# A change to a kernel

A Trainium2 kernel in raw Bass. Each change is traced through the code before it is run; then its result is given, and at the end why.

## The inputs

The reference program's inputs, by name, type and shape:

~~~text
x: float32 [32, 128, 512]
ctx_2048: float32 [32, 128, 512]
L0_attn_Wq: float32 [512, 512]
L0_attn_Wk: float32 [512, 512]
L0_attn_Wv: float32 [512, 512]
L0_attn_Wo: float32 [512, 512]
L0_xattn_gamma: float32 []
L0_ffn_w1: float32 [2048, 512]
L0_ffn_b1: float32 [2048]
L0_ffn_ln_g: float32 [2048]
L0_ffn_ln_b: float32 [2048]
L0_ffn_w2: float32 [512, 2048]
L0_ffn_b2: float32 [512]
~~~

## The kernel

This version passes the check below. Parts that the changes do not touch are left out, as marked.

~~~python
from contextlib import ExitStack
import concourse.bass as bass
import numpy as np
from concourse import mybir
F32 = mybir.dt.float32
F32R = mybir.dt.float32r
BF16 = mybir.dt.bfloat16
ALU = mybir.AluOpType
ACT = mybir.ActivationFunctionType
AX = mybir.AxisListType
P = 128
S = 128
D = 512
KC = D // P
NH = 16
DH = D // NH
HPC = P // DH
XH = 8
XD = S // XH
F = 2048
# ... lines 21 to 23 left out
PARTS = 2
# ... lines 25 to 28 left out
HALF = P // 2
# ... lines 30 to 32 left out
def later(b):
    return not (isinstance(b, int) and b == 0)
def pipeline(eng, NB, depth, step, also=None):
    for t in range(depth + 1):
        step(t, lambda k: k <= t)
        if also:
            also(t)
    with eng.Fori(depth + 1, NB) as t:
        step(t, lambda k: True)
    for t in range(NB, NB + depth):
        step(t, lambda k: t - k < NB)
def self_attention(nc, NB, t_in, scratch):
    with ExitStack() as ctx:
        def sb(name, shape, dt=F32):
            return ctx.enter_context(nc.sbuf_tensor("a_" + name, shape, dt))
        def sem(name):
            return ctx.enter_context(nc.semaphore("a_" + name))
        stage = [sb(f"stage{n}", [P, KC, D]) for n in range(4)]
        w_hi = sb("w_hi", [P, KC, 3 * D], F32R)
        w_lo = sb("w_lo", [P, KC, 3 * D], F32R)
        wo_hi = sb("wo_hi", [P, KC, D], F32R)
        wo_lo = sb("wo_lo", [P, KC, D], F32R)
        ident = sb("ident", [P, P])
        ident_b = sb("ident_b", [P, P], BF16)
        mask4 = sb("mask4", [P, HPC, P], BF16)
        cos = sb("cos", [P, DH])
        sin = sb("sin", [P, DH])
        xT = sb("xT", [P, D])
        xT_hi = sb("xT_hi", [P, KC, P], F32R)
        xT_lo = sb("xT_lo", [P, KC, P], F32R)
        x = sb("x", [P, D])
        q_raw = sb("q_raw", [P, D])
        q_sin = sb("q_sin", [P, D])
        q_rot = sb("q_rot", [P, D])
# ... lines 67 to 80 stand in the diff
        bn = sb("bn", [P, 6])
        mv = sb("mv", [P, 2])
        vare = sb("vare", [P, 1])
        neg_half = sb("neg_half", [P, 1])
        rstd = sb("rstd", [P, 1])
        x1 = sb("x1", [P, D])
        x1_part = sb("x1_part", [P, PARTS, D], F32R)
# ... lines 88 to 94 stand in the diff
        w_lo_done = sem("w_lo_done")
        pool_const = sem("pool_const")
        xT_ld = sem("xT_ld")
        x_ld = sem("x_ld")
        c_ld = sem("c_ld")
        x1_st = sem("x1_st")
        part_st = sem("part_st")
# ... lines 102 to 124 stand in the diff
        out_done = sem("out_done")
        sum_done = sem("sum_done")
        stat_done = sem("stat_done")
        rstd_done = sem("rstd_done")
        x1_done = sem("x1_done")
        x1_split = sem("x1_split")
        c_split = sem("c_split")
        pool_passed = sem("pool_passed")
        dve_passed = sem("dve_passed")
        CONSTS = 4 + HPC
        block = ctx.enter_context(nc.Block())
        @block.sync
        def _(sp):
            def load_weight(n, w):
                sp.dma_start(stage[n][:, :, :], t_in[w]).then_inc(w_ld[n], 16)
            def step(t, on):
# ... lines 141 to 149 left out
                if on(2):
                    b = t - 2
                    if later(b):
                        sp.wait_ge(sum_done, b)
                    sp.dma_start(x[:, :], rows(t_in["x"], b)).then_inc(x_ld, 16)
                    sp.wait_ge(c_split, 2 * b + 2)
                    for j in range(PARTS):
                        dst = scratch["c_part"][bass.ds(b * PARTS * P + j * P, P), :]
                        sp.dma_start(dst.rearrange("(d h) q -> h d q", h=XH), c_part[:, j, :].bitcast(F32)).then_inc(
                            cpart_st, 16)
                if on(3):
# ... lines 161 to 186 stand in the diff
            sp.wait_ge(cpart_st, 16 * PARTS * NB)
        @block.gpsimd
        def _(pool):
            pool.memset(neg_half[:, :], -0.5).then_inc(pool_const, 1)
            def copy(out, in_):
                pool.sem_inc(pool_passed, 1)
                return pool.tensor_scalar(out, in_, 1.0, 0.0, ALU.mult, ALU.add)
# ... lines 194 to 200 stand in the diff
                                   xT_hi[:, :, :].bitcast(F32), ALU.subtract).then_inc(xT_split, 1)
# ... lines 202 to 208 stand in the diff
                for e in range(2):
                    pool.tensor_tensor(s3[:, :, e:DH:2], q3[:, :, 1 - e:DH:2],
                                       sin[:, e:DH:2].unsqueeze(1).broadcast_to([P, NH, DH // 2]),
                                       ALU.mult).then_inc(q_rope, 1)
                pool.tensor_tensor(r3, q3, cos[:, :].unsqueeze(1).broadcast_to([P, NH, DH]),
                                   ALU.mult).then_inc(q_rope, 1)
                pool.wait_ge(q_rope, 4 * b + 3)
                pool.tensor_tensor(q_rot[:, :], q_rot[:, :], q_sin[:, :], ALU.add).then_inc(q_rope, 1)
            def split2(src, part, s, b):
                copy(part[:, 0, :], src).then_inc(s, 1)
                pool.wait_ge(s, 2 * b + 1)
                pool.tensor_tensor(part[:, 1, :], src, part[:, 0, :].bitcast(F32), ALU.subtract).then_inc(s, 1)
            def power(b):
                pool.wait_ge(stat_done, 3 * b + 3)
                if later(b):
                    pool.wait_ge(x1_done, b)
                pool.tensor_tensor(rstd[:, :], vare[:, :], neg_half[:, :], ALU.pow).then_inc(rstd_done, 1)
            def split_x1(b):
                pool.wait_ge(x1_done, b + 1)
                if later(b):
                    pool.wait_ge(part_st, 16 * PARTS * b)
                split2(x1[:, :], x1_part, x1_split, b)
            def split_ctx(b):
                pool.wait_ge(c_ld, 16 * b + 16)
                if later(b):
# ... lines 234 to 330 stand in the diff
                for e in range(2):
                    dve.tensor_tensor(s3[:, :, e:DH:2], k3[:, :, 1 - e:DH:2],
                                      sin[:, e:DH:2].unsqueeze(1).broadcast_to([P, NH, DH // 2]),
# ... lines 334 to 362 stand in the diff
                dve.wait_ge(stat_done, 3 * b + 1)
                dve.sem_inc(dve_passed, 1)
                dve.bn_aggr(mv[:, :], bn[:, :]).then_inc(stat_done, 1)
                dve.wait_ge(stat_done, 3 * b + 2)
                dve.tensor_scalar(vare[:, :], mv[:, 1:2], EPS, None, ALU.add).then_inc(stat_done, 1)
            def norm_x1(b):
                dve.wait_ge(rstd_done, b + 1)
                if later(b):
                    dve.wait_ge(x1_st, 16 * b)
# ... lines 372 to 419 stand in the diff
            pipeline(dve, NB, 2, step)
        @block.tensor
        def _(pe):
            def triple(out, a_hi, a_lo, b_hi, b_lo):
                n = 0
                for a, b in ((a_hi, b_hi), (a_hi, b_lo), (a_lo, b_hi)):
                    for c in range(KC):
                        last = pe.matmul(out, a[:, c, :], b[:, c, :], start=(n == 0), stop=(n == 3 * KC - 1))
# ... lines 428 to 533 stand in the diff
    UNITS = XH * KC
    STEPS = XH
    def half(e, n=ROWS):
        return slice(HALF * e, HALF * e + n)
    def bank_of(k):
        return k % 3
    with ExitStack() as ctx:
        def sb(name, shape, dt=F32):
            return ctx.enter_context(nc.sbuf_tensor("b_" + name, shape, dt))
        def sem(name):
            return ctx.enter_context(nc.semaphore("b_" + name))
        xs = [[sb(f"xs{p}{g}", [P, 2, D], F32R) for g in range(2)] for p in range(2)]
        cs = [[sb(f"cs{p}{g}", [P, 2, D], F32R) for g in range(2)] for p in range(2)]
        ident = sb("ident", [P, P])
        cT_in = sb("cT_in", [P, KC, S])
        vT = [sb(f"vT{p}", [P, KC, XH, 2 * XD]) for p in range(2)]
        prob = [sb(f"prob{i}", [P, D]) for i in range(8)]
        smax = [sb(f"smax{g}", [P, 2, 2, KC]) for g in range(2)]
        neg_max = [sb(f"neg_max{g}", [XG * KC, P]) for g in range(2)]
        max_part = [sb(f"max_part{g}", [XG * KC, PARTS, P], F32R) for g in range(2)]
        heads = [sb(f"heads{g}", [P, D]) for g in range(2)]
        den = sb("den", [P, XH * D // P])
        rcp = sb("rcp", [P, XH * D // P])
        gamma = sb("gamma", [P, 1])
        rden = sb("rden", [P, XH * D // P])
# ... lines 559 to 566 left out
        score_done = sem("score_done")
        exp_done = sem("exp_done")
        max_score = sem("max_score")
        max_done = sem("max_done")
# ... lines 571 to 574 left out
        av_done = sem("av_done")
# ... lines 576 to 578 left out
        rden_done = sem("rden_done")
# ... lines 580 to 590 left out
        def pairs(eng, pair):
            pair(0, True, False)
            if NB > 4:
                with eng.Fori(1, NB // 2 - 1) as s:
# ... lines 595 to 597 left out
        def _(sp):
            def load_stacks(s, p, g):
                b = 2 * s + p
                def part_rows(src, e, part, n):
                    rows_of = src[bass.ds(b * (PARTS * P) + part * P, n * P), :].rearrange(
                        "(r h) q -> r h q", h=XH)
                    return rows_of[:, XG * g + 2 * e:XG * g + 2 * e + 2, :]
                for e in range(2):
                    for band, part, n in X_BANDS:
                        at = HALF * e + XD * band
                        sp.dma_start(xs[p][g][at:at + n * XD, :, :].bitcast(F32),
                                     part_rows(scratch["x_part"], e, part, n)).then_inc(stack_ld[p][g], 16)
                    for band, part, n in C_BANDS:
                        at = HALF * e + XD * band
                        sp.dma_start(cs[p][g][at:at + n * XD, :, :].bitcast(F32),
# ... lines 613 to 619 left out
            def load_den(b):
                for g in range(2):
                    sp.wait_ge(heads_st[g], 16 * b + 16)
                    src = scratch["heads"][bass.ds(b * (2 * P) + g * P, P), :].rearrange(
                        "(h r) q -> h r q", r=2 * XD)[:, XD, :]
                    sp.dma_start(den[64 * g:64 * (g + 1), :], src).then_inc(den_ld, 16)
            def store_rden(b):
                sp.wait_ge(rden_done, 2 * b + 3)
                sp.dma_start(scratch["rden"][bass.ds(b * P, P), :], rden[:, :]).then_inc(rden_st, 16)
            sp.wait_ge(ones_done, 2)
            load_stacks(0, 0, 0)
            sp.dma_start(ident[:, :], t_in["ident"]).then_inc(const_ld, 16)
# ... lines 632 to 638 left out
            def load_weights(m, c):
                cols = slice(c * F, (c + 1) * F)
                sp.dma_start(ffn_stage[m][:, cols], t_in[("w1T", "w2T")[m]][:, cols]).then_inc(ffn_ld[m], 16)
            def step(s, p, first, last, load, weights=((), ())):
# ... lines 643 to 649 left out
                if load:
                    sp.wait_ge(score_done, PAIRS * t + PAIRS // 2)
# ... lines 652 to 657 left out
                if load:
                    sp.wait_ge(score_done, PAIRS * t + PAIRS)
# ... lines 660 to 678 left out
        def _(pool):
# ... lines 680 to 689 left out
            def values(s, p, first=False):
                b = 2 * s + p
                pool.wait_ge(cT_ld, 16 * b + 16)
                if not first:
                    pool.wait_ge(av_done, STEPS * (b - 1))
                pool.sem_inc(pool_passed, 1)
                pool.tensor_scalar(vT[p][:, :, :, 0:XD], cT_in[:, :, :].rearrange("p c (h d) -> p c h d", h=XH),
                                   1.0, 0.0, ALU.mult, ALU.add).then_inc(vT_done, 1)
            def store_max(s, p, g, first=False):
                at = 4 * (2 * s + p) + 2 * g
# ... lines 700 to 704 left out
                pool.tensor_scalar(max_part[g][:, 0, :], neg_max[g][:, :], 1.0, 0.0, ALU.mult, ALU.add).then_inc(
                    part_done, 1)
                pool.wait_ge(part_done, at + 1)
                pool.tensor_tensor(max_part[g][:, 1, :], neg_max[g][:, :], max_part[g][:, 0, :].bitcast(F32),
                                   ALU.subtract).then_inc(part_done, 1)
                pool.wait_ge(part_done, at + 2)
# ... lines 711 to 716 left out
            values(0, 0, first=True)
            store_max(0, 0, 0, first=True)
            def step(s, p, first, last):
                store_max(s, p, 1, first=first)
                if not last:
                    values(*after(s, p), first=first)
# ... lines 723 to 728 left out
        def _(act):
            def copy_heads(b, g, first=False):
                act.wait_ge(av_done, STEPS * b + KC * (g + 1))
                if not first:
                    act.wait_ge(heads_st[g], 16 * b)
                act.activation(heads[g][:, :], av_ps[:, :], ACT.Copy).then_inc(heads_done, 1)
            def evict_max(b, g, first=False):
# ... lines 736 to 738 left out
                act.activation(neg_max[g][:, :], m_ps[0][0:XG * KC, 0, 0:P], ACT.Copy).then_inc(neg_done, 1)
            def step(t, first, second=False, last=False):
                for n in range(STEPS):
                    for j in range(XG):
                        k = XG * n + j
                        if j % 2 == 0:
                            act.wait_ge(score_done, PAIRS * t + k // 2 + 1)
                        if j == 0 and not (first and n < 2):
                            act.wait_ge(av_done, STEPS * t + n - 1)
                        act.activation(prob[k % 8][:, :], e_ps[bank_of(k)][:, :], ACT.Exp, scale=0.25).then_inc(
                            exp_done, 1)
# ... lines 750 to 764 left out
        def _(dve):
            def pair_max(b, u):
# ... lines 767 to 769 left out
                dve.tensor_reduce(smax[g][:, :, j, qc], m_ps[u % 2][:, :, :], AX.X, ALU.max,
                                  negate=True).then_inc(max_done, 1)
            def reciprocals(b, first=False):
                dve.wait_ge(den_ld, 32 * b + 32)
                dve.reciprocal(rcp[:, :], den[:, :]).then_inc(rden_done, 1)
                dve.wait_ge(rden_done, 2 * b + 2)
                if not first:
                    dve.wait_ge(rden_st, 16 * b)
                dve.tensor_scalar(rden[:, :], rcp[:, :], gamma[:, 0:1], None, ALU.mult).then_inc(rden_done, 1)
            dve.memset(rcp[:, :], 0.0).then_inc(rden_done, 1)
            dve.wait_ge(rden_done, 1)
# ... lines 781 to 783 left out
            def step(s, p, first, second, last):
                t = 2 * s + p
                for n in range(STEPS):
# ... lines 787 to 791 left out
                    if last and n in (0, STEPS - 1):
                        m = min(n, 1)
                        dve.wait_ge(ffn_ld[m], 16 * KC)
                        for c in range(KC):
                            dve.tensor_reduce(ffn_abs[:, m, c:c + 1], ffn_stage[m][:, c * F:(c + 1) * F], AX.X,
                                              ALU.add, apply_absolute_value=True).then_inc(ffn_sums, 1)
# ... lines 798 to 804 left out
        def _(pe):
            def max_unit(s, p, u, first=False, after_mt=None):
# ... lines 807 to 811 left out
                if not (first and u < 2):
                    pe.wait_ge(max_done, PAIRS * b + u - 1)
# ... lines 814 to 819 left out
            def transpose_max(s, p, g, beside):
                pe.wait_ge(max_done, beside)
                pe.transpose(m_ps[0][0:XG * KC, 0, 0:P], smax[g][:, :, :, :].rearrange("p e b c -> p (e b c)"),
                             ident[:, :]).then_inc(mt_done, 1)
            def products(s, p, n, first=False):
                b = 2 * s + p
                g, lc = divmod(n, KC)
                pe.wait_ge(exp_done, UNITS * b + XG * n + XG)
# ... lines 828 to 831 left out
                for h in range(XG):
                    e, j = divmod(h, 2)
                    last = pe.matmul(av_ps[2 * XD * h:2 * XD * (h + 1), :], vT[p][:, lc, XG * g + h, :],
                                     prob[(XG * n + 2 * j + e) % 8][:, :], start=(lc == 0), stop=(lc == KC - 1))
                last.then_inc(av_done, 1)
            def score_unit(s, p, u, first):
# ... lines 838 to 842 left out
                if u >= 1:
                    pe.wait_ge(exp_done, UNITS * t + 2 * u - 1)
                elif not first:
                    pe.wait_ge(exp_done, UNITS * t)
# ... lines 847 to 849 left out
                last.then_inc(score_done, 1)
# ... lines 851 to 878 left out
def feed_forward(nc, NB, t_in, scratch, stage, w_abs, out):
    N1 = F // D
    B1_ROWS = 3
    LAG = 4
    with ExitStack() as ctx:
        def sb(name, shape, dt=F32):
            return ctx.enter_context(nc.sbuf_tensor("c_" + name, shape, dt))
        def sem(name):
            return ctx.enter_context(nc.semaphore("c_" + name))
# ... lines 888 to 893 left out
        ident = sb("ident", [P, P])
        ident_b = sb("ident_b", [P, P], BF16)
# ... lines 896 to 904 left out
        rden = sb("rden", [P, D])
# ... lines 906 to 1025 left out
        def _(sp):
            for c, d in ((ones[:, :], t_in["ones"]), (ident_b[:, :], t_in["ident_b"]), (ident[:, :], t_in["ident"])):
                sp.dma_start(c, d).then_inc(const_ld, 16)
            sp.dma_start(b1_in[:, :], t_in["b1"].unsqueeze(0)).then_inc(b1_ld, 16)
# ... lines 1030 to 1036 left out
            def step(t, on):
                if on(0):
                    if later(t):
                        sp.wait_ge(x2_sum_done, t)
                    src = scratch["heads"][bass.ds(t * (2 * P), 2 * P), :].rearrange(
                        "(h r) q -> h r q", r=2 * XD)[:, 0:XD, :]
                    sp.dma_start(head[:, :], src).then_inc(up_ld, 16)
                    src = scratch["rden"][bass.ds(t * XH, XH), :].unsqueeze(1).broadcast_to([XH, XD, D])
                    sp.dma_start(rden[:, :], src).then_inc(up_ld, 16)
# ... lines 1046 to 1058 left out
            pipeline(sp, NB, 8, step, also=vectors)
# ... lines 1060 to 1062 left out
        def _(pool):
# ... lines 1064 to 1067 left out
            pool.tensor_scalar(b1_rows[0:1, :], b1_in[:, :], 1.0, 0.0, ALU.mult, ALU.add).then_inc(b1_split, 1)
            pool.wait_ge(b1_split, 1)
            pool.tensor_tensor(b1_lo[:, :], b1_in[:, :], b1_rows[0:1, :].bitcast(F32), ALU.subtract).then_inc(b1_split, 1)
            def unshift(m, c):
                dst = (w1 if m == 0 else w2)[:, :, :].rearrange("p a b -> p (a b)")
                pool.wait_ge(w_clipped, KC * m + c + 1)
                pool.tensor_scalar(dst[:, c * F:(c + 1) * F], stage[m][:, c * F:(c + 1) * F], 1.0, -ROUND,
                                   ALU.mult, ALU.add).then_inc(w_done, 1)
            def x2_var(b):
                pool.wait_ge(up_stat, 2 * b + 2)
                pool.sem_inc(pool_passed, 1)
                pool.tensor_scalar(up_var[:, :], up_mv[:, 1:2], 1.0, EPS, ALU.mult, ALU.add).then_inc(up_var_done, 1)
# ... lines 1080 to 1084 left out
            def x2_ratio(b):
                pool.wait_ge(up_rstd_done, b + 1)
                pool.sem_inc(pool_passed, 1)
                pool.tensor_scalar(up_ratio[:, :], up_mv[:, 1:2], up_rstd[:, 0:1], up_rstd[:, 0:1], ALU.mult,
                                   ALU.mult).then_inc(up_ratio_done, 1)
            def x2_mean_square(b):
                pool.wait_ge(up_ratio_done, b + 1)
                pool.sem_inc(pool_passed, 1)
                pool.tensor_scalar(up_ms[:, :], up_ratio[:, :], 1.0, EPS, ALU.mult, ALU.add).then_inc(up_ms_done, 1)
# ... lines 1094 to 1098 left out
            def scale_heads(b):
# ... lines 1100 to 1102 left out
                pool.tensor_tensor(x2_head[:, :], head[:, :], rden[:, :], ALU.mult).then_inc(heads_scaled, 1)
            def mid_variance(b):
                pool.wait_ge(mid_ss_done, b + 1)
                pool.sem_inc(pool_passed, 1)
                pool.tensor_scalar(mid_var[:, :], mid_ss[:, :], 1.0 / F, EPS, ALU.mult, ALU.add).then_inc(
# ... lines 1108 to 1113 left out
            def undo_scale(b):
                pool.wait_ge(up_scales, 4 * b + 4)
                pool.sem_inc(pool_passed, 1)
                pool.tensor_scalar(up_undq[:, :], up_inv[:, :], w_scale[:, 0:1], 127.0, ALU.mult, ALU.mult).then_inc(
# ... lines 1118 to 1122 left out
                pool.tensor_scalar(up_undq_part[:, 0:2], up_undq[:, 0:1].broadcast_to([P, 2]), 1.0, 0.0, ALU.mult,
                                   ALU.add).then_inc(undq_done, 1)
                pool.wait_ge(undq_done, 3 * b + 2)
                pool.tensor_tensor(up_undq_part[:, 2:3], up_undq[:, :], up_undq_part[:, 0:1].bitcast(F32),
                                   ALU.subtract).then_inc(undq_done, 1)
            def take_scale(b, new=True):
# ... lines 1129 to 1133 left out
                pool.tensor_scalar(up_dq_move[:, 0:LAG - 1], up_dq[:, 0:LAG - 1], 1.0, 0.0, ALU.mult, ALU.add).then_inc(
# ... lines 1135 to 1210 left out
        def _(act):
            act.wait_ge(pool_const, 3)
            def scale(m, c):
# ... lines 1214 to 1216 left out
                act.activation(part, part, ACT.Identity, bias=magic[:, 0:1],
                               scale=w_scale[:, m:m + 1]).then_inc(w_scaled, 1)
            def h_square(b):
# ... lines 1220 to 1222 left out
                act.activation(square[:, :], h_act[:, :], ACT.Square, bias=mid_neg[:, 0:1],
                               accum_out=mid_ss[:, 0:1]).then_inc(mid_ss_done, 1)
# ... lines 1225 to 1238 left out
            def silu(b):
# ... lines 1240 to 1244 left out
                act.activation(h_act[:, :], h_ps[:, :, :].rearrange("p n d -> p (n d)"), ACT.Silu,
                               scale=up_dq[:, LAG - 1:LAG]).then_inc(silu_done, 1)
# ... lines 1247 to 1256 left out
            def round_h(b):
                act.wait_ge(dn_scales, 3 * b + 3)
                act.activation(h_ln[:, :], h_ln[:, :], ACT.Identity, bias=magic[:, 0:1],
                               scale=dn_q[:, 0:1]).then_inc(rounded, 1)
# ... lines 1261 to 1459 left out
        def _(pe):
# ... lines 1461 to 1464 left out
            def transpose_h(b, g):
# ... lines 1466 to 1468 left out
                for c in range(8):
                    at = (8 * g + c) * P
# ... lines 1471 to 1514 left out
def decoder_layer(nc, NB, t_in, out):
# ... lines 1516 to 1522 left out
    rden = dram("scratch_rden", [NB * XH, D])
# ... lines 1524 to 1545 left out
def kernel(**inputs):
# ... lines 1547 to 1550 left out
    NB = x.shape[0]
# ... lines 1552 to 1574 left out
~~~

## The check

Each version is built for the chip and then run in the instruction-level simulator with its race detector on. The run must end, and the outputs must be finite and agree with the reference within bounds. A version can fail by a data race, a semaphore race, a deadlock, NaN or inf, wrong values, a read of memory that it has not written, or a refusal by the build. The simulator fills memory that was never written with NaN and refuses most reads of bytes that still belong to an earlier tile. The race detector takes semaphore waits and drains, with what follows from them, as order. Queue order serves between TensorE's matmuls and transposes, except in the row-tile case below; on another engine it does not order a compute instruction's write after an earlier compute instruction's read, whatever the distance. It also counts as data races, when nothing orders them, two engines on one PSUM bank and 32-partition quadrant, reads included; two matmuls from different row tiles of one tiling mode into one bank and quadrant; and two Pool instructions in which different Q7 cores both read or both write the same 16 partitions, the cores being counted from each operand's start partition. A wait on an engine's compute instruction covers its earlier compute instructions. Most reads of SBUF or PSUM bytes last written under another tensor's name are refused, padding included.

## Change 1, to the kernel above

~~~diff
--- before.py
+++ after.py
@@ -67,14 +67,16 @@
         k_sin = sb("k_sin", [P, D])
         k_cos = sb("k_cos", [P, D])
         k_rot = sb("k_rot", [P, D])
-        v1 = sb("v1", [P, NH, DH + 1])
+        v = sb("v", [P, KC, HPC, DH])
         qT = sb("qT", [P, KC, P])
-        kT = sb("kT", [P, KC, HPC, P])
-        smax = sb("smax", [P, NH])
-        prob = sb("prob", [P, NH, P])
-        probT = sb("probT", [P, NH, P])
-        rden = sb("rden", [P, NH])
-        o = sb("o", [P, NH, DH])
+        kT = sb("kT", [P, KC, P])
+        neg_max = sb("neg_max", [P, HPC, KC])
+        prob = sb("prob", [P, HPC, KC, P])
+        probT = sb("probT", [P, HPC, KC, P])
+        den = sb("den", [P, HPC, KC])
+        rden = sb("rden", [P, KC, HPC])
+        rdenT = sb("rdenT", [P, KC, P])
+        oT = sb("oT", [P, KC, P])
         oT_hi = sb("oT_hi", [P, KC, P], F32R)
         oT_lo = sb("oT_lo", [P, KC, P], F32R)
         x1_sum = sb("x1_sum", [P, D])
@@ -88,7 +90,7 @@
         c_in = sb("c_in", [P, D])
         c_part = sb("c_part", [P, PARTS, D], F32R)
         bank = [ctx.enter_context(nc.psum_tensor(f"a_bank{i}", [P, D], F32)) for i in range(8)]
-        v_ps, q_ps, k_ps, o_ps = bank[4], bank[5], bank[6], bank[7]
+        s_ps, (v_ps, q_ps, k_ps, o_ps) = bank[:4], bank[4:]
         w_ld = [sem(f"w_ld{n}") for n in range(4)]
         const_ld = sem("const_ld")
         w_hi_done = sem("w_hi_done")
@@ -102,23 +104,27 @@
         cpart_st = sem("cpart_st")
         xT_hi_done = sem("xT_hi_done")
         xT_split = sem("xT_split")
-        proj_done = sem("proj_done")
+        q_proj = sem("q_proj")
+        k_proj = sem("k_proj")
+        v_proj = sem("v_proj")
         q_raw_done = sem("q_raw_done")
         v_done = sem("v_done")
         q_rope = sem("q_rope")
         k_rope = sem("k_rope")
-        tr_done = sem("tr_done")
-        trT_done = sem("trT_done")
-        score_done = sem("score_done")
-        smax_done = sem("smax_done")
-        sub_done = sem("sub_done")
+        q_tr = sem("q_tr")
+        k_tr = sem("k_tr")
+        qT_done = sem("qT_done")
+        kT_done = sem("kT_done")
+        score_done = [sem(f"score_done{j}") for j in range(HPC)]
+        max_done = sem("max_done")
         exp_done = sem("exp_done")
-        pT_done = sem("pT_done")
+        prob_tr = sem("prob_tr")
         pT_act = sem("pT_act")
         pT_dve = sem("pT_dve")
+        rden_done = sem("rden_done")
+        spread_done = sem("spread_done")
+        rdenT_done = sem("rdenT_done")
         av_done = sem("av_done")
-        rden_done = sem("rden_done")
-        o_done = sem("o_done")
         oT_done = sem("oT_done")
         oT_hi_done = sem("oT_hi_done")
         oT_lo_done = sem("oT_lo_done")
@@ -161,26 +167,28 @@
                     b = t - 3
                     sp.wait_ge(x1_done, b + 1)
                     sp.dma_start(rows(scratch["x1"], b), x1[:, :]).then_inc(x1_st, 16)
+                if on(4):
+                    b = t - 4
                     sp.wait_ge(x1_split, 2 * b + 2)
                     for j in range(PARTS):
                         dst = scratch["x_part"][bass.ds(b * PARTS * P + j * P, P), :]
                         sp.dma_start(dst.rearrange("(d h) q -> h d q", h=XH), x1_part[:, j, :].bitcast(F32)).then_inc(
                             part_st, 16)
-            load_weight(1, "wkT")
+            load_weight(0, "wqT")
             step(0, lambda k: k == 0)
             for c, d in ((ident[:, :], t_in["ident"]), (ident_b[:, :], t_in["ident_b"]), (cos[:, :], t_in["cos"]),
                          (sin[:, :], t_in["sin"])):
                 sp.dma_start(c, d).then_inc(const_ld, 16)
             for h in range(HPC):
                 sp.dma_start(mask4[:, h, :], t_in["mask"]).then_inc(const_ld, 16)
-            load_weight(0, "wqT")
+            load_weight(1, "wkT")
             load_weight(2, "wvT")
             load_weight(3, "woT")
-            for t in range(1, 4):
+            for t in range(1, 5):
                 step(t, lambda k: k <= t)
-            with sp.Fori(4, NB) as t:
+            with sp.Fori(5, NB) as t:
                 step(t, lambda k: True)
-            for t in range(NB, NB + 3):
+            for t in range(NB, NB + 4):
                 step(t, lambda k: t - k < NB)
             sp.wait_ge(x1_st, 16 * NB)
             sp.wait_ge(part_st, 16 * PARTS * NB)
@@ -194,7 +202,9 @@
             def split_xT(b):
                 pool.wait_ge(xT_ld, 16 * b + 16)
                 if later(b):
-                    pool.wait_ge(proj_done, 3 * b)
+                    pool.wait_ge(q_proj, b)
+                    pool.wait_ge(k_proj, b)
+                    pool.wait_ge(v_proj, b)
                 copy(xT_hi[:, :, :], xT[:, :].rearrange("p (c n) -> p c n", c=KC)).then_inc(xT_hi_done, 1)
                 pool.wait_ge(xT_hi_done, b + 1)
                 pool.tensor_tensor(xT_lo[:, :, :], xT[:, :].rearrange("p (c n) -> p c n", c=KC),
@@ -202,7 +212,7 @@
             def rope_q(b):
                 pool.wait_ge(q_raw_done, b + 1)
                 if later(b):
-                    pool.wait_ge(tr_done, 2 * b)
+                    pool.wait_ge(q_tr, b)
                 q3 = q_raw[:, :].rearrange("p (h d) -> p h d", h=NH)
                 s3 = q_sin[:, :].rearrange("p (h d) -> p h d", h=NH)
                 r3 = q_rot[:, :].rearrange("p (h d) -> p h d", h=NH)
@@ -234,97 +244,105 @@
                     pool.wait_ge(cpart_st, 16 * PARTS * b)
                 split2(c_in[:, :], c_part, c_split, b)
             def step(t, on):
+                if on(2):
+                    split_ctx(t - 2)
+                if on(4):
+                    split_x1(t - 4)
+                if on(1):
+                    rope_q(t - 1)
+                if on(3):
+                    power(t - 3)
                 if on(0):
                     split_xT(t)
-                if on(1):
-                    split_ctx(t - 1)
-                if on(3):
-                    power(t - 3)
-                    split_x1(t - 3)
-                if on(0):
-                    rope_q(t)
             pool.wait_ge(pool_const, 1)
             pool.wait_ge(const_ld, 16 * CONSTS)
-            pipeline(pool, NB, 3, step)
+            pipeline(pool, NB, 4, step)
         @block.scalar
         def _(act):
-            for n in (1, 0, 2, 3):
+            for n in range(4):
                 act.wait_ge(w_ld[n], 16)
                 dst = w_hi[:, :, n * D:(n + 1) * D] if n < 3 else wo_hi[:, :, :]
                 act.activation(dst, stage[n][:, :, :], ACT.Copy).then_inc(w_hi_done, 1)
             def query(b):
-                act.wait_ge(proj_done, 3 * b + 2)
+                act.wait_ge(q_proj, b + 1)
                 if later(b):
                     act.wait_ge(q_rope, 4 * b)
-                act.activation(q_raw[:, :], q_ps[:, :], ACT.Copy).then_inc(q_raw_done, 1)
+                act.activation(q_raw[:, :], q_ps[:, :], ACT.Copy,
+                               scale=float(1.0 / np.sqrt(np.float32(DH)))).then_inc(q_raw_done, 1)
             def values(b):
-                act.wait_ge(proj_done, 3 * b + 3)
-                if later(b):
-                    act.wait_ge(av_done, 2 * b)
-                else:
-                    act.wait_ge(rden_done, 1)
-                act.activation(v1[:, :, 0:DH], v_ps[:, :].rearrange("p (h d) -> p h d", h=NH),
-                               ACT.Copy).then_inc(v_done, 1)
+                act.wait_ge(v_proj, b + 1)
+                if later(b):
+                    act.wait_ge(av_done, b)
+                act.activation(v[:, :, :, :].rearrange("p c j d -> p (c j d)"), v_ps[:, :], ACT.Copy).then_inc(
+                    v_done, 1)
+            def q_transposed(b):
+                act.wait_ge(q_tr, b + 1)
+                if later(b):
+                    for j in range(HPC):
+                        act.wait_ge(score_done[j], b)
+                act.activation(qT[:, :, :], q_ps[:, :].rearrange("p (c n) -> p c n", c=KC), ACT.Copy).then_inc(
+                    qT_done, 1)
             def k_transposed(b):
-                act.wait_ge(tr_done, 2 * b + 1)
-                if later(b):
-                    act.wait_ge(score_done, 4 * b)
-                for j in range(HPC):
-                    lo, hi = DH * j, DH * (j + 1)
-                    last = act.activation(kT[lo:hi, :, j, :],
-                                          k_ps[lo:hi, :].rearrange("p (c n) -> p c n", c=KC), ACT.Copy)
-                last.then_inc(trT_done, 1)
-            def q_transposed(b):
-                act.wait_ge(tr_done, 2 * b + 2)
-                if later(b):
-                    act.wait_ge(score_done, 4 * b)
-                act.activation(qT[:, :, :], q_ps[:, :].rearrange("p (c n) -> p c n", c=KC),
-                               ACT.Copy).then_inc(trT_done, 1)
-            def exponentials(b, g):
-                act.wait_ge(sub_done, 4 * b + 2 * g + 2)
-                act.activation(prob[:, 8 * g:8 * g + 8, :], prob[:, 8 * g:8 * g + 8, :], ACT.Exp,
-                               scale=float(1.0 / np.sqrt(np.float32(DH)))).then_inc(exp_done, 1)
-            def prob_transposed(b, g):
-                act.wait_ge(pT_done, 4 * b + g + 1)
-                if g == 0 and later(b):
-                    act.wait_ge(av_done, 2 * b - 1)
-                act.activation(probT[:, 4 * g:4 * g + 4, :], bank[g][:, :].rearrange("p (h n) -> p h n", h=4),
-                               ACT.Copy).then_inc(pT_act, 1)
+                act.wait_ge(k_tr, b + 1)
+                act.activation(kT[:, :, :], k_ps[:, :].rearrange("p (c n) -> p c n", c=KC), ACT.Copy).then_inc(
+                    kT_done, 1)
+            def exponentials(b, j):
+                act.wait_ge(max_done, 4 * b + j + 1)
+                if later(b):
+                    act.wait_ge(prob_tr, 4 * b - 3 + j)
+                    act.wait_ge(rden_done, b)
+                for c in range(KC):
+                    last = act.activation(prob[:, j, c, :], s_ps[j][:, c * P:(c + 1) * P], ACT.Exp,
+                                          bias=neg_max[:, j, c:c + 1], accum_out=den[:, j, c:c + 1])
+                last.then_inc(exp_done, 1)
+            def prob_transposed(b, j):
+                act.wait_ge(prob_tr, 4 * b + j + 1)
+                if later(b):
+                    act.wait_ge(av_done, b)
+                act.activation(probT[:, j, :, :], s_ps[j][:, :].rearrange("p (c n) -> p c n", c=KC), ACT.Copy).then_inc(
+                    pT_act, 1)
+            def spread_out(b):
+                act.wait_ge(spread_done, b + 1)
+                if later(b):
+                    act.wait_ge(oT_done, b)
+                act.activation(rdenT[:, :, :], v_ps[:, :].rearrange("p (c n) -> p c n", c=KC), ACT.Copy).then_inc(
+                    rdenT_done, 1)
             def out_high(b):
                 act.wait_ge(oT_done, b + 1)
                 if later(b):
                     act.wait_ge(out_done, b)
-                act.activation(oT_hi[:, :, :], o_ps[:, :].rearrange("p (c n) -> p c n", c=KC),
-                               ACT.Copy).then_inc(oT_hi_done, 1)
+                act.activation(oT_hi[:, :, :], oT[:, :, :], ACT.Copy).then_inc(oT_hi_done, 1)
             def step(t, on):
                 if on(1):
-                    exponentials(t - 1, 0)
+                    exponentials(t - 1, 2)
                 if on(0):
                     query(t)
+                if on(1):
+                    exponentials(t - 1, 3)
+                    values(t - 1)
+                    prob_transposed(t - 1, 0)
+                    prob_transposed(t - 1, 2)
+                    spread_out(t - 1)
+                if on(0):
+                    q_transposed(t)
                     k_transposed(t)
                 if on(1):
-                    exponentials(t - 1, 1)
-                    prob_transposed(t - 1, 0)
-                    prob_transposed(t - 1, 1)
+                    out_high(t - 1)
                 if on(0):
-                    values(t)
-                    q_transposed(t)
-                if on(1):
-                    out_high(t - 1)
+                    exponentials(t, 0)
+                    exponentials(t, 1)
             pipeline(act, NB, 1, step)
         @block.vector
         def _(dve):
-            dve.memset(kT[:, :, :, :].rearrange("p c j n -> p (c j n)"), 0.0).then_inc(k_rope, 1)
-            dve.memset(v1[:, :, :].rearrange("p h d -> p (h d)"), 1.0).then_inc(rden_done, 1)
-            for done, n in enumerate((1, 0, 2, 3)):
-                dve.wait_ge(w_hi_done, done + 1)
+            for n in range(4):
+                dve.wait_ge(w_hi_done, n + 1)
                 hi, lo = ((w_hi[:, :, n * D:(n + 1) * D], w_lo[:, :, n * D:(n + 1) * D]) if n < 3
                           else (wo_hi[:, :, :], wo_lo[:, :, :]))
                 dve.tensor_tensor(lo, stage[n][:, :, :], hi.bitcast(F32), ALU.subtract).then_inc(w_lo_done, 1)
             def rope_k(b):
-                dve.wait_ge(proj_done, 3 * b + 1)
-                if later(b):
-                    dve.wait_ge(tr_done, 2 * b - 1)
+                dve.wait_ge(k_proj, b + 1)
+                if later(b):
+                    dve.wait_ge(k_tr, b)
                 k3 = k_ps[:, :].rearrange("p (h d) -> p h d", h=NH)
                 s3 = k_sin[:, :].rearrange("p (h d) -> p h d", h=NH)
                 c3 = k_cos[:, :].rearrange("p (h d) -> p h d", h=NH)
@@ -334,29 +352,29 @@
                                       ALU.mult).then_inc(k_rope, 1)
                 dve.tensor_tensor(c3, k3, cos[:, :].unsqueeze(1).broadcast_to([P, NH, DH]),
                                   ALU.mult).then_inc(k_rope, 1)
-                dve.wait_ge(k_rope, 4 * b + 4)
+                dve.wait_ge(k_rope, 4 * b + 3)
                 dve.tensor_tensor(k_rot[:, :], k_cos[:, :], k_sin[:, :], ALU.add).then_inc(k_rope, 1)
             def out_low(b):
                 dve.wait_ge(oT_hi_done, b + 1)
-                dve.tensor_tensor(oT_lo[:, :, :], o_ps[:, :].rearrange("p (c n) -> p c n", c=KC),
-                                  oT_hi[:, :, :].bitcast(F32), ALU.subtract).then_inc(oT_lo_done, 1)
-            def maxima(b, g):
-                dve.wait_ge(score_done, 4 * b + g + 1)
-                dve.tensor_reduce(smax[:, 4 * g:4 * g + 4], bank[g][:, :].rearrange("p (h n) -> p h n", h=4), AX.X,
-                                  ALU.max).then_inc(smax_done, 1)
-            def shift(b, g):
-                dve.wait_ge(smax_done, 4 * b + g + 1)
-                if later(b):
-                    dve.wait_ge(pT_done, 4 * b - 3 + g)
-                dve.tensor_tensor(prob[:, 4 * g:4 * g + 4, :], bank[g][:, :].rearrange("p (h n) -> p h n", h=4),
-                                  smax[:, 4 * g:4 * g + 4].unsqueeze(2).broadcast_to([P, 4, P]),
-                                  ALU.subtract).then_inc(sub_done, 1)
+                dve.tensor_tensor(oT_lo[:, :, :], oT[:, :, :], oT_hi[:, :, :].bitcast(F32),
+                                  ALU.subtract).then_inc(oT_lo_done, 1)
+            def maxima(b, j):
+                dve.wait_ge(score_done[j], b + 1)
+                if later(b):
+                    dve.wait_ge(exp_done, 4 * b - 3 + j)
+                dve.tensor_reduce(neg_max[:, j, :], s_ps[j][:, :].rearrange("p (c n) -> p c n", c=KC), AX.X, ALU.max,
+                                  negate=True).then_inc(max_done, 1)
+            def denominators(b):
+                dve.wait_ge(exp_done, 4 * b + 4)
+                if later(b):
+                    dve.wait_ge(spread_done, b)
+                dve.reciprocal(rden[:, :, :], den[:, :, :].rearrange("p j c -> p c j")).then_inc(rden_done, 1)
             def residual(b):
                 dve.wait_ge(out_done, b + 1)
                 dve.wait_ge(x_ld, 16 * b + 16)
                 if later(b):
                     dve.wait_ge(x1_done, b)
-                dve.tensor_tensor(x1_sum[:, :], v_ps[:, :], x[:, :], ALU.add).then_inc(sum_done, 1)
+                dve.tensor_tensor(x1_sum[:, :], o_ps[:, :], x[:, :], ALU.add).then_inc(sum_done, 1)
             def statistics(b):
                 dve.wait_ge(sum_done, b + 1)
                 dve.bn_stats(bn[:, :], x1_sum[:, :]).then_inc(stat_done, 1)
@@ -372,48 +390,39 @@
                     dve.wait_ge(x1_split, 2 * b)
                 dve.tensor_scalar(x1[:, :], x1_sum[:, :], mv[:, 0:1], rstd[:, 0:1], ALU.subtract,
                                   ALU.mult).then_inc(x1_done, 1)
-            def prob_transposed(b, g):
-                dve.wait_ge(pT_done, 4 * b + g + 1)
-                if g == 2 and later(b):
-                    dve.wait_ge(av_done, 2 * b)
-                dve.tensor_copy(probT[:, 4 * g:4 * g + 4, :],
-                                bank[g][:, :].rearrange("p (h n) -> p h n", h=4)).then_inc(pT_dve, 1)
-            def normalise(b, g):
-                av = (o_ps, bank[0])[g]
-                a3 = av[:, 0:8 * (DH + 1)].rearrange("p (h d) -> p h d", h=8)
-                dve.wait_ge(av_done, 2 * b + 1 + g)
-                dve.reciprocal(rden[:, 8 * g:8 * g + 8], a3[:, :, DH]).then_inc(rden_done, 1)
-                dve.wait_ge(rden_done, 2 * b + 2 + g)
-                if later(b):
-                    dve.wait_ge(oT_done, b)
-                dve.tensor_tensor(o[:, 8 * g:8 * g + 8, :], a3[:, :, 0:DH],
-                                  rden[:, 8 * g:8 * g + 8].unsqueeze(2).broadcast_to([P, 8, DH]),
-                                  ALU.mult).then_inc(o_done, 1)
+            def prob_transposed(b, j):
+                dve.wait_ge(prob_tr, 4 * b + j + 1)
+                if later(b):
+                    dve.wait_ge(av_done, b)
+                dve.tensor_copy(probT[:, j, :, :], s_ps[j][:, :].rearrange("p (c n) -> p c n", c=KC)).then_inc(
+                    pT_dve, 1)
+            def normalise(b):
+                dve.wait_ge(rdenT_done, b + 1)
+                dve.wait_ge(av_done, b + 1)
+                if later(b):
+                    dve.wait_ge(oT_lo_done, b)
+                dve.tensor_tensor(oT[:, :, :], o_ps[:, :].rearrange("p (c n) -> p c n", c=KC),
+                                  rdenT[:, :, :], ALU.mult).then_inc(oT_done, 1)
             def step(t, on):
+                if on(2):
+                    residual(t - 2)
+                    statistics(t - 2)
                 if on(1):
-                    maxima(t - 1, 0)
-                    shift(t - 1, 0)
-                    maxima(t - 1, 1)
+                    prob_transposed(t - 1, 1)
+                    denominators(t - 1)
                 if on(0):
                     rope_k(t)
-                if on(2):
-                    out_low(t - 2)
                 if on(1):
-                    shift(t - 1, 1)
-                    maxima(t - 1, 2)
-                    maxima(t - 1, 3)
-                    shift(t - 1, 2)
-                    shift(t - 1, 3)
-                if on(2):
-                    residual(t - 2)
+                    prob_transposed(t - 1, 3)
+                    normalise(t - 1)
+                if on(0):
+                    maxima(t, 0)
                 if on(1):
-                    prob_transposed(t - 1, 2)
-                    prob_transposed(t - 1, 3)
-                    normalise(t - 1, 0)
-                if on(2):
-                    statistics(t - 2)
-                if on(1):
-                    normalise(t - 1, 1)
+                    out_low(t - 1)
+                if on(0):
+                    maxima(t, 1)
+                    maxima(t, 2)
+                    maxima(t, 3)
                 if on(2):
                     norm_x1(t - 2)
             dve.wait_ge(const_ld, 16 * CONSTS)
@@ -428,106 +437,94 @@
                         n += 1
                 return last
             def project(b, n):
-                ps = (q_ps, k_ps, v_ps)[n]
-                if n == 1:
+                ps, done = ((q_ps, q_proj), (k_ps, k_proj), (v_ps, v_proj))[n]
+                if n == 0:
                     pe.wait_ge(xT_split, b + 1)
                 if not later(b):
-                    pe.wait_ge(w_lo_done, (2, 1, 3)[n])
-                if n < 2 and later(b):
-                    pe.wait_ge(trT_done, 2 * b - n)
-                if n == 2 and later(b):
-                    if isinstance(b, int) and b == 1:
-                        pe.wait_ge(v_done, 1)
-                    else:
-                        pe.wait_ge(sum_done, b - 1)
+                    pe.wait_ge(w_lo_done, n + 1)
+                else:
+                    pe.wait_ge((qT_done, kT_done, rdenT_done)[n], b)
                 cols = slice(n * D, (n + 1) * D)
-                triple(ps[:, :], xT_hi, xT_lo, w_hi[:, :, cols], w_lo[:, :, cols]).then_inc(proj_done, 1)
-            def transpose(b, src, dst, ready, at):
-                pe.wait_ge(ready, at)
+                triple(ps[:, :], xT_hi, xT_lo, w_hi[:, :, cols], w_lo[:, :, cols]).then_inc(done, 1)
+            def transpose(src, dst, done):
                 for c in range(KC):
                     last = pe.transpose(dst[:, c * P:(c + 1) * P], src[:, c * P:(c + 1) * P], ident[:, :])
-                last.then_inc(tr_done, 1)
-            def scores(b, c):
-                if c == 0:
-                    pe.wait_ge(trT_done, 2 * b + 2)
-                if later(b):
-                    if c < 2:
-                        pe.wait_ge(pT_act, 2 * b - 1 + c)
-                    else:
-                        pe.wait_ge(pT_dve, 2 * b - 3 + c)
-                    if c == 0:
-                        pe.wait_ge(o_done, 2 * b)
-                pe.matmul(bank[c][:, :], qT[:, c, :], kT[:, c, :, :].rearrange("p j n -> p (j n)"),
-                          start=True, stop=False)
-                pe.matmul(bank[c][:, :], ident_b[:, :], mask4[:, :, :].rearrange("p j n -> p (j n)"),
-                          start=False, stop=True).then_inc(score_done, 1)
-            def transpose_out(b):
-                pe.wait_ge(o_done, 2 * b + 2)
+                last.then_inc(done, 1)
+            def transpose_q(b):
+                pe.wait_ge(q_rope, 4 * b + 4)
+                transpose(q_rot, q_ps, q_tr)
+            def transpose_k(b):
+                pe.wait_ge(k_rope, 4 * b + 4)
+                transpose(k_rot, k_ps, k_tr)
+            def scores(b):
+                pe.wait_ge(qT_done, b + 1)
+                pe.wait_ge(kT_done, b + 1)
+                if later(b):
+                    pe.wait_ge(pT_act, 2 * b)
+                    pe.wait_ge(pT_dve, 2 * b)
+                for j in range(HPC):
+                    pe.matmul(s_ps[j][:, :], ident_b[:, :], mask4[:, :, :].rearrange("p j n -> p (j n)"),
+                              start=True, stop=False)
                 for c in range(KC):
-                    last = pe.transpose(o_ps[:, c * P:(c + 1) * P],
-                                        o[:, c * HPC:(c + 1) * HPC, :].rearrange("p h d -> p (h d)"), ident[:, :])
-                last.then_inc(oT_done, 1)
+                    for j in range(HPC):
+                        r = slice(DH * j, DH * (j + 1))
+                        mm = pe.matmul(s_ps[j][:, c * P:(c + 1) * P], qT[r, c, :], kT[r, c, :],
+                                       start=False, stop=(c == KC - 1))
+                        if c == KC - 1:
+                            mm.then_inc(score_done[j], 1)
+            def transpose_prob(b, j):
+                pe.wait_ge(exp_done, 4 * b + j + 1)
+                for c in range(KC):
+                    last = pe.transpose(s_ps[j][:, c * P:(c + 1) * P], prob[:, j, c, :], ident[:, :])
+                last.then_inc(prob_tr, 1)
+            def spread(b):
+                pe.wait_ge(rden_done, b + 1)
+                pe.wait_ge(v_done, b + 1)
+                for c in range(KC):
+                    last = pe.matmul(v_ps[:, c * P:(c + 1) * P],
+                                     rden[:, c, :].unsqueeze(2).broadcast_to([P, HPC, DH]), ident[:, :],
+                                     start=True, stop=True)
+                last.then_inc(spread_done, 1)
+            def attend(b):
+                pe.wait_ge(pT_act, 2 * b + 2)
+                pe.wait_ge(pT_dve, 2 * b + 2)
+                if later(b):
+                    pe.wait_ge(sum_done, b)
+                for c in range(KC):
+                    for j in range(HPC):
+                        last = pe.matmul(o_ps[DH * j:DH * (j + 1), c * P:(c + 1) * P], v[:, c, j, :],
+                                         probT[:, j, c, :], start=True, stop=True)
+                last.then_inc(av_done, 1)
             def out_projection(b):
                 pe.wait_ge(oT_hi_done, b + 1)
                 pe.wait_ge(oT_lo_done, b + 1)
-                if isinstance(b, int) and b == NB - 1:
-                    pe.wait_ge(v_done, NB)
-                else:
-                    pe.wait_ge(v_done, b + 2)
                 if not later(b):
                     pe.wait_ge(w_lo_done, 4)
-                triple(v_ps[:, :], oT_hi, oT_lo, wo_hi, wo_lo).then_inc(out_done, 1)
-            def transpose_prob(b, g):
-                pe.wait_ge(exp_done, 2 * b + g // 2 + 1)
-                for h in range(4 * g, 4 * g + 4):
-                    last = pe.transpose(bank[g][:, (h % 4) * P:(h % 4 + 1) * P], prob[:, h, :], ident[:, :])
-                last.then_inc(pT_done, 1)
-            def attend(b, g):
-                av = (o_ps, bank[0])[g]
-                if g == 0:
-                    pe.wait_ge(v_done, b + 1)
-                    pe.wait_ge(pT_act, 2 * b + 2)
-                    if later(b):
-                        pe.wait_ge(oT_lo_done, b)
-                else:
-                    pe.wait_ge(pT_dve, 2 * b + 2)
-                for h in range(8):
-                    last = pe.matmul(av[:, h * (DH + 1):(h + 1) * (DH + 1)], probT[:, 8 * g + h, :],
-                                     v1[:, 8 * g + h, :], start=True, stop=True)
-                last.then_inc(av_done, 1)
+                triple(o_ps[:, :], oT_hi, oT_lo, wo_hi, wo_lo).then_inc(out_done, 1)
             def step(t, on):
-                if on(2):
-                    transpose_prob(t - 2, 3)
-                    attend(t - 2, 0)
-                    attend(t - 2, 1)
-                if on(1):
-                    transpose(t - 1, q_rot, q_ps, q_rope, 4 * (t - 1) + 4)
-                if on(0):
-                    project(t, 1)
-                if on(1):
-                    scores(t - 1, 0)
-                if on(2):
-                    transpose_out(t - 2)
-                if on(1):
-                    scores(t - 1, 1)
-                    scores(t - 1, 2)
                 if on(0):
                     project(t, 0)
-                if on(1):
-                    scores(t - 1, 3)
-                if on(2):
-                    out_projection(t - 2)
-                if on(0):
-                    transpose(t, k_rot, k_ps, k_rope, 4 * t + 5)
                 if on(1):
                     transpose_prob(t - 1, 0)
                     transpose_prob(t - 1, 1)
                 if on(0):
+                    project(t, 1)
+                if on(1):
+                    transpose_prob(t - 1, 2)
+                    transpose_prob(t - 1, 3)
+                    spread(t - 1)
+                if on(0):
+                    transpose_q(t)
+                    transpose_k(t)
+                if on(1):
+                    attend(t - 1)
+                if on(0):
+                    scores(t)
                     project(t, 2)
                 if on(1):
-                    transpose_prob(t - 1, 2)
+                    out_projection(t - 1)
             pe.wait_ge(const_ld, 16 * CONSTS)
-            pipeline(pe, NB, 2, step)
+            pipeline(pe, NB, 1, step)
 def cross_attention(nc, NB, t_in, scratch, ffn_stage, ffn_abs):
     XG = XH // 2
     PAIRS = XH * KC // 2
~~~

### Trace

1. The hunks in order.
- Buffers: `v1`, wide `kT`, `smax`, `o` go; `v`, narrow `kT`, `neg_max`, `den`, `rdenT`, `oT` come; `prob` and `probT` become [P, HPC, KC, P].
- PSUM: `s_ps = bank[:4]`; banks 4 to 7 keep their names.
- Semaphores: `proj_done`, `tr_done`, `trT_done`, `pT_done` and others split into `q_proj`, `q_tr`, four `score_done` and so on.
- sync: `x1_part` stores move to `on(4)`; weight order 0, 1, 2, 3.
- gpsimd: step order and depth 4; `rope_q` one step later.
- scalar: q scaled in `query`; exp reads PSUM with bias and `accum_out`; `spread_out`.
- vector: both memsets go, `k_rope` counts drop by one; `denominators`, `normalise` on `oT`.
- tensor: row-tiled `scores`, `spread`, column-tiled `attend`, depth 1.

2. Space. Per partition `kT` falls by 6144 bytes and `o` by 2048; `rdenT`, `oT` and `den` add 4160; `v` is 64 below `v1`. The sum falls. Semaphores lose 8 names and gain 15.

3. Head layout. Column 128c+32j+d goes to partition 32j+d of `qT[:, c, :]`. The score for (c, j) lands in `s_ps[j][:, c*P:...]`, so `neg_max[:, j, c]`, `den[:, j, c]` and `prob[:, j, c, :]` agree. `v[:, c, j, :]` is column 128c+32j. `attend` writes partitions 32j.. at columns of c, the layout of `oT`. `spread` gives rden[q, c, j] at partition 32j+d, column q, the same layout. The scale moved from exp to q; the mask is then added unscaled, which still masks, and `negate=True` supplies the negative maximum as bias. The values agree.

4. Score accumulation. Does the mask matmul survive? `start=True` on the whole bank clears and sets every column; the four c slices then add with `start=False`. The Trainium skill's PSUM page says a matmul without the first flag adds where the bit is set, so all four slices add onto the mask. No second `start=True` comes in that bank before `transpose_prob`, which waits for `exp_done`.

5. Row tiles. `qT[r, c, :]` with r = 32j..32j+31 selects row tile j, and tile j writes only `s_ps[j]`. Different row tiles of one mode therefore never share a bank. The mask matmul spans all 128 rows, another tiling mode, and precedes on the same queue. `score_done[j]` is raised by the c=3 matmul of its own tile, so it follows the earlier three slices there. One semaphore per tile avoids needing an order across tiles. Start partitions 0, 32, 64, 96 are legal.

6. `s_ps` reuse. `maxima(b, j)` waits `score_done[j]` at b+1; exp waits `max_done` at 4b+j+1; `transpose_prob` waits `exp_done` at 4b+j+1; the copies wait `prob_tr`. `scores(b+1)` waits `pT_act` and `pT_dve` at 2b+2, both copies of each engine. With b=5: exp j=2 gives 23, and the transpose waits for 23. Each bank passes hand to hand.

7. Small buffers. `neg_max`: `exp_done` at 4b-3+j is exactly exp j of batch b-1. `prob`: `prob_tr` at 4b-3+j likewise. `den`: `rden_done` at b. `rden`: `spread_done` at b. `rdenT`: `oT_done` at b. `oT`: `oT_lo_done` at b, which itself follows `oT_hi_done`, so both readers are past. `oT_lo` leans on `out_high` having waited `out_done`. `v` and `probT`: `av_done` at b. All match.

8. Projection banks. `q_ps` is read by `query`, then overwritten by `transpose_q`; the wait `q_rope` 4b+4 carries `q_raw_done`. `k_ps` likewise through `k_rope`: two, one and one increments, so 4b+3 before the add is right now that the memset's increment has gone. `project(b, n)` waits `qT_done`, `kT_done`, `rdenT_done` at b, the last readers. `spread` waits `v_done` before overwriting `v_ps`. `qT` waits all four `score_done`, and `kT` follows on the same sequencer.

9. `o_ps`. `attend(b)` waits `sum_done` at b, so `residual(b-1)` has read. `out_projection(b)` waits `oT_hi_done`, after `normalise`. Column tiles share the bank in disjoint quadrants; one increment on the last is sound, since the skill's TensorE page states that matmuls complete in program order.

10. Was anything written only by the removed memsets? The zeros in the wide `kT` and the ones in `v1` are no longer needed: `kT` is fully copied, K is 32, and sums come from `accum_out`. Each `den` column is written before `reciprocal`, which waits 4b+4.

11. Deadlock, first trips. PE step 0 reaches `transpose_q(0)`, needing `rope_q(0)` in Pool step 1. Is it behind `split_xT(1)`, which needs `v_proj` 1, later on PE? No: `rope_q` is issued before `split_xT` in that step. ACT runs `query(0)`, then the transposes, then exp 0 and 1; DVE runs `rope_k(0)`, then the maxima. PE then reaches `project(0, 2)`.

12. Middle trip, t=6. PE needs exp(5, 2) and exp(5, 3); ACT places `query(6)` between them, met by `project(6, 0)` already issued. `denominators(5)` follows `residual(4)`, whose `out_projection(4)` ended PE step 5 and whose x comes in SP step 6. `transpose_q(6)` needs Pool step 7: `split_ctx(5)`, whose `cpart_st` 160 comes from SP step 6; `split_x1(3)`, needing `x1_done` 4 from DVE step 5 and stores from SP step 6; then `rope_q(6)`. DVE runs `rope_k(6)` before `normalise(5)`. `out_low(5)` precedes maxima 1 to 3, and `out_projection(5)` comes after `project(6, 2)`. `norm_x1(4)` waits for `power(4)` in Pool step 7. No cycle appears; lines 141 to 149 are left out.

13. Tail. At t=NB, `attend(NB-1)` wants `sum_done` NB-1, from `residual(NB-2)` in the same DVE step. `residual(NB-1)` runs at NB+1, `power(NB-1)` at NB+2, `split_x1(NB-1)` at NB+3, and SP's last trip stores it.

14. Operands. `normalise` and `residual` take one PSUM input each. The `spread` weight has a zero step in its last dimension, which is an element step and encodable; whether the builder takes a three-dimensional weight is not settled by the lines, though nothing printed forbids it. GpSimd touches no PSUM.

15. Weighing. No count, layout or order was found wrong. The riskiest new access is the row-tiled score matmul into a bank the mask matmul just wrote; the mask matmul's other tiling mode closes it, with `s_ps[j]` tied to row slice j for the score tiles among themselves. What remains is doubt over the builder and the broadcast weight. The forecast is a pass.

Verdict before the run: it passes the check (chance of passing: 77 in 100).

### Result

The version was refused by the build.

~~~text
AssertionError: matmul: the stationary operand (lhsT) lowers to [[16, 128], [1, 4], [0, 32]], which must be a [K, M] pattern with exactly one free dimension (got 3 dims including the partition dim); slice or rearrange lhsT so its free dims merge (the compiler back end: "RHS AP can only have one free dimension")
  line 527, in _: pipeline(pe, NB, 1, step)
  line 37, in pipeline: step(t, lambda k: k <= t)
  line 515, in step: spread(t - 1)
  line 484, in spread: last = pe.matmul(v_ps[:, c * P:(c + 1) * P],
~~~

## Trying a fix

The message refuses the weight of `spread`. Its pattern is `[16, 128]` for the partitions of `rden` (KC * HPC = 16 elements a row), then `[1, 4]` for the four heads j and `[0, 32]` for the broadcast over DH. Steps 1 and 0 do not merge, so two free dimensions remain where one is allowed. The change's `rden[:, c, :].unsqueeze(2).broadcast_to([P, HPC, DH])` sets it off; step 14 left exactly this open. A repair can supply 128 adjacent weights per c. Letting `reciprocal` write each value 32 times does so, and keeps the one matmul per c. Storing `den` as c, j makes that input two free dimensions, the form the rope multiplications use. The other stationary operands printed in the change are slices with one free dimension.

~~~diff
--- before.py
+++ after.py
@@ -74,6 +74,6 @@
         prob = sb("prob", [P, HPC, KC, P])
         probT = sb("probT", [P, HPC, KC, P])
-        den = sb("den", [P, HPC, KC])
-        rden = sb("rden", [P, KC, HPC])
+        den = sb("den", [P, KC, HPC])
+        rden = sb("rden", [P, NH, DH])
         rdenT = sb("rdenT", [P, KC, P])
         oT = sb("oT", [P, KC, P])
@@ -294,5 +294,5 @@
                 for c in range(KC):
                     last = act.activation(prob[:, j, c, :], s_ps[j][:, c * P:(c + 1) * P], ACT.Exp,
-                                          bias=neg_max[:, j, c:c + 1], accum_out=den[:, j, c:c + 1])
+                                          bias=neg_max[:, j, c:c + 1], accum_out=den[:, c, j:j + 1])
                 last.then_inc(exp_done, 1)
             def prob_transposed(b, j):
@@ -369,5 +369,6 @@
                 if later(b):
                     dve.wait_ge(spread_done, b)
-                dve.reciprocal(rden[:, :, :], den[:, :, :].rearrange("p j c -> p c j")).then_inc(rden_done, 1)
+                dve.reciprocal(rden[:, :, :], den[:, :, :].rearrange("p c j -> p (c j)").unsqueeze(2).broadcast_to(
+                    [P, NH, DH])).then_inc(rden_done, 1)
             def residual(b):
                 dve.wait_ge(out_done, b + 1)
@@ -483,5 +484,5 @@
                 for c in range(KC):
                     last = pe.matmul(v_ps[:, c * P:(c + 1) * P],
-                                     rden[:, c, :].unsqueeze(2).broadcast_to([P, HPC, DH]), ident[:, :],
+                                     rden[:, c * HPC:(c + 1) * HPC, :].rearrange("p h d -> p (h d)"), ident[:, :],
                                      start=True, stop=True)
                 last.then_inc(spread_done, 1)
~~~

Each weight slice now lowers to 128 adjacent elements, one free dimension, and head 4c+j still reaches partitions 32j to 32j+31. No semaphore or count changes. `rden` grows from 64 to 2048 bytes per partition, below the 4096 that the change freed. The new risk is `reciprocal` reading a broadcast input. A second fault may stand behind the refusal, chiefly in the tiled `scores` and `attend`, whose build had not finished; the trace's reasoning there favours a pass. Chance of passing: 77 in 100.

The patched version passed the check.

The run confirms the cause: with 128 adjacent weights per c the build takes `spread`, and the check passes. It confirms the four edits together; no hunk ran alone, and the patched version was not run on a chip. The patch cures the fault for the check and adds no order. It gives up the small `rden`: 1984 more bytes per partition, and 512 reciprocals instead of 16.

## Why change 1 failed

The rule comes from the message: a stationary operand is a [K, M] pattern with one free dimension. Two dimensions of more than one element each merge only where the outer step equals the inner step times its count; for a zero-step broadcast that product is 0, and the heads are one element apart. Before the change no such operand stood here: exp summed nothing, and `normalise` broadcast `rden` as a vector operand, which may keep several free dimensions.

On a chip. The build refuses this version, so no program exists and nothing reaches a chip.

The trace in hindsight. Step 14 reached the place and let it go: "whether the builder takes a three-dimensional weight is not settled by the lines, though nothing printed forbids it." It called the zero step "an element step and encodable", which answers a different question. The SBUF page of the Trainium skill gives operands a 4-D layout in general; the builder's rule for the stationary operand is narrower, and step 15 forecast a pass with that doubt still open.

The printed code gave a sign. The old `transpose_out` merged its heads with a "p h d -> p (h d)" rearrange before the matmul, and `v[:, c, j, :]` and `qT[r, c, :]` keep one free dimension by their index. Among the matmul operands printed in the change, the `rden` broadcast alone has two that cannot merge.

Of the deciding steps, 4 and 5 hold: the patched version keeps the mask accumulation and the row tiles as they were.

To carry over. When a change adds a broadcast or rearranged stationary operand to a matmul, write out its steps and counts and check that the free dimensions merge into one. A zero-step broadcast inside a stepped dimension of more than one element does not merge.
